# A change to a kernel

A Trainium2 kernel in raw Bass. Each change is traced through the code before it is run; then its result is given, and at the end why.

## The inputs

From the reference program:

~~~python
kernel_name = 'mk_lm_tower_d1_tok_ids768_r4_acb811'
~~~

The reference program's inputs, by name, type and shape:

~~~text
x: int32 [64, 128]
itok_BS_0_1003: int32 [64, 128]
itok_BS_0_5: int32 [64, 128]
mask_BS_i1_0: int32 [64, 128]
L0_tok_problem_table: float32 [12504, 192]
L0_tok_skill_table: float32 [254, 192]
L0_tok_correct_table: float32 [6, 192]
L0_tok_segment_table: float32 [3, 192]
L0_tok_pe: float32 [128, 192]
L0_tok_combine_w: float32 [1, 5]
L0_tok_combine_b: float32 [1]
L0_attn_qkv_w: float32 [2304, 192]
L0_attn_qkv_b: float32 [2304]
L0_attn_proj_w: float32 [192, 768]
L0_attn_proj_b: float32 [192]
L0_ffn_ln1_g: float32 [192]
L0_ffn_ln1_b: float32 [192]
L0_ffn_qkv_w: float32 [192, 576]
L0_ffn_qkv_b: float32 [576]
L0_ffn_proj_w: float32 [192, 192]
L0_ffn_proj_b: float32 [192]
L0_ffn_ln2_g: float32 [192]
L0_ffn_ln2_b: float32 [192]
L0_ffn_gate_w: float32 [192, 8]
L0_ffn_w1: float32 [8, 192, 768]
L0_ffn_b1: float32 [8, 768]
L0_ffn_w2: float32 [8, 768, 192]
L0_ffn_b2: float32 [8, 192]
~~~

## The kernel

This version passes the check below. Parts that the changes do not touch are left out, as marked.

~~~python
from contextlib import ExitStack, contextmanager
import numpy as np
import concourse.bass as bass
from concourse import mybir
F32 = mybir.dt.float32
F16 = mybir.dt.float16
I32 = mybir.dt.int32
U32 = mybir.dt.uint32
ALU = mybir.AluOpType
ACT = mybir.ActivationFunctionType
AX = mybir.AxisListType.X
P = 128
D = 192
DB = D - P
HEADS = 12
HALF = 384
# ... lines 17 to 23 stand in the diff
GROUP = 4
def wait(eng, sem, value):
    if not (isinstance(value, int) and value <= 0):
        eng.wait_ge(sem, value)
def waits_apart(eng, over, *waits):
    waits = [(sem, value if isinstance(value, int) else eng.to_reg(value)) for sem, value in waits]
    eng.wait_ge(*over)
    for sem, value in waits:
        wait(eng, sem, value)
def pipeline(eng, n_seq, turn, alone=1, unroll=2):
    def one_turn(t, place):
        def run(step, behind, *args):
            s = t - behind
            if not isinstance(t, int) or 0 <= s < n_seq:
                step(s, (place - behind) % unroll, *args)
# ... lines 39 to 60 left out
def build(nc, A, out):
    n_seq = A["x"].shape[1]
    S_ALL = n_seq * D
    with ExitStack() as whole:
        def sb(name, shape, dt, ctx=whole):
            return ctx.enter_context(nc.sbuf_tensor(name, shape, dt))
        def sem(name):
            return whole.enter_context(nc.semaphore(name))
# ... lines 69 to 74 left out
        pairs = [whole.enter_context(nc.psum_tensor(f"banks{i}", [P, 2, 512], F32)) for i in range(4)]
# ... lines 76 to 89 left out
def phases(nc, A, out, h_all, ident, ident16, ones_rows, neg_low, half_pow, pairs, sb, sem, n_seq):
    psum = [pairs[i // 2][:, i % 2, :] for i in range(8)]
    with ExitStack() as later:
# ... lines 93 to 95 left out
        given = SecondWeights(kept, sem, n_seq)
# ... lines 97 to 106 left out
def first_attention(nc, A, h_all, ident, ident16, ones_rows, neg_low, half_pow, pairs, given, route, sb, sem, n_seq):
# ... lines 108 to 111 left out
    SCALE = float(HD) ** -0.5 / W2
# ... lines 113 to 128 left out
    rows = [[sb(f"{n}_rows{u}", [P, D], F32) for u in range(2)] for n in ("problem", "skill", "pair")]
# ... lines 130 to 167 left out
    bank_w = [pairs[2][:, u, :] for u in range(2)]
# ... lines 169 to 182 left out
    weights_ready = sem("a_weights_ready")
# ... lines 184 to 225 left out
    with block:
        @block.sync
        def _(sp):
# ... lines 229 to 235 left out
            for m in range(sizes[3]):
                at = n_corr * m
                sp.dma_start(corr_rows[at + 1:at + n_corr, :], tables[2][1:n_corr, :]).then_inc(loaded, 16)
                if m > 0:
                    sp.dma_start(seg_rows[at:at + n_corr, :], tables[3][m, :].partition_broadcast(n_corr)).then_inc(loaded, 16)
# ... lines 241 to 293 left out
        def _(act):
# ... lines 295 to 309 left out
            def take_qk(s, u, j):
                act.wait_ge(part_filled[j], s + 1)
                wait(act, scores_filled[j // 2], s - 1)
                dst, scale = ((q, -SCALE), (k, 1.0))[j % 2]
                nc.scalar.activation(dst[u][:, HALF * (j // 2):HALF * (j // 2 + 1)], bank_w[j % 2][:, 0:HALF], ACT.Copy,
                                     scale=scale).then_inc(qk_ready[j], 1)
# ... lines 316 to 355 left out
        def _(dve):
# ... lines 357 to 454 left out
            def ot_low(t, u, j):
                dve.wait_ge(ot_hi_ready[j], t + 1)
                c = slice(3 * j, 3 * j + 3)
                nc.vector.tensor_tensor(ot_lo[:, c, :].rearrange("p c k -> p (c k)"), bank_o[j][:, 0:HALF],
                                        ot_hi[:, c, :].rearrange("p c k -> p (c k)"), ALU.subtract).then_inc(ot_lo_ready[j], 1)
            def add_output(t, u):
                dve.wait_ge(out_filled, t + 1)
                dve.wait_ge(bias_added, t + 1)
                nc.vector.scalar_tensor_tensor(h_all[:, seq(t)], bank_o[0][:, 0:D], 1.0 / W2, h_all[:, seq(t)],
                                               ALU.mult, ALU.add).then_inc(h_ready, 1)
# ... lines 465 to 468 left out
            dve.wait_ge(weights_ready, 1)
            to_lo(w_qk.a_lo[:], stage[:, 0, :], w_qk.a_hi[:]).then_inc(split_step, 1)
            dve.wait_ge(weights_ready, 2)
            to_lo(w_qk.b_lo[0:DB, :], stage[0:DB, 1, :], w_qk.b_hi[0:DB, :]).then_inc(split_step, 1)
            dve.wait_ge(weights_ready, 5)
# ... lines 474 to 477 left out
            nc.vector.tensor_tensor(bias_out[:], bank_o[0][:, 0:D], bias_out[:], ALU.add).then_inc(split_step, 1)
            dve.wait_ge(weights_ready, 7)
# ... lines 480 to 506 left out
        def _(pe):
# ... lines 508 to 516 left out
            def transpose_y(s, u):
# ... lines 518 to 521 left out
                nc.tensor.transpose(bank_w[0][:, P:2 * P], y[u][:, P:2 * P], ident[:]).then_inc(xt_filled, 1)
# ... lines 523 to 609 left out
class SecondWeights:
# ... lines 611 to 618 left out
        self.norm1 = sb("u_norm1", [P, 4], F32)
        self.norm2 = sb("u_norm2", [P, 4], F32)
        self.bv = sb("u_bv_col", [P, 2], F32)
        self.expert_no = sb("u_expert_no", [P, N_EXP], F32)
        self.token_rows = sb("u_token_rows", [P, n_seq], F32)
        self.loaded = sem("b_loaded")
    def load(self, nc, sp, A, route):
# ... lines 626 to 643 left out
        sp.dma_start(self.expert_no[:], A["expert_no"].partition_broadcast(P)).then_inc(done, 16)
# ... lines 645 to 647 left out
def second_attention(nc, A, h_all, ident, ident16, ones_rows, half_pow, pairs, given, route, mix, table, sb, sem, n_seq):
# ... lines 649 to 652 left out
    SCALE = float(HD) ** -0.5 / (W_SCALE * W_SCALE)
# ... lines 654 to 656 left out
    w_p = given.wp
    w_g = Split(sb, "u_g", N_EXP)
    gain1 = sb("u_gain1", [P, 2], F32)
# ... lines 660 to 662 left out
    bg_hi = sb("u_bg_hi", [33, N_EXP], F16)
    bqk_hi = sb("u_bqk_hi", [97, QK], F16)
    bv = sb("u_bv", [P, 2], F32)
    def ring(name, shape, dt, n=2):
# ... lines 667 to 675 stand in the diff
    xt = ring("u_xt", [P, 4, P], F16)
    q = ring("u_q", [P, CH * P], F32)
    k = ring("u_k", [P, CH * P], F32)
    v_hi = ring("u_v_hi", [P, HEADS, VW], F16)
    v_lo = ring("u_v_lo", [P, HEADS, HD], F16)
    low = ring("u_low", [P, 2, 3], F32)
    prob = ring("u_prob", [P, 2, 3, P], F32)
    pt_hi = ring("u_pt_hi", [P, 2, HALF], F16)
    pt_lo = ring("u_pt_lo", [P, 2, HALF], F16)
# ... lines 685 to 687 left out
    x1 = ring("u_x1_", [P, D], F32)
    stats2 = ring("u_stats2_", [P, 6], F32)
    moments2 = ring("u_moments2_", [P, 2], F32)
    var_eps = ring("u_var_eps", [P, 1], F32)
    rstd2 = ring("u_rstd2_", [P, 1], F32)
    z2 = ring("u_z2_", [P, D], F32)
# ... lines 694 to 708 stand in the diff
    all_ones = sb("u_all_ones", [P, P], F16)
    counted = ring("u_counted", [P, 2, N_EXP], F32)
    place = ring("u_place", [P, N_EXP], F32)
    picked_place = sb("u_picked_place", [P, N_EXP], F32)
    slot_f = ring("u_slot_f", [P, 2], F32)
    slot_now = ring("u_slot_now", [P, 2], I32)
    bank_st = pairs[0:2]
# ... lines 716 to 721 stand in the diff
    hi_ready = sem("b_hi_ready")
    bias_made = sem("b_bias_made")
    bv_made = sem("b_bv_made")
# ... lines 725 to 727 left out
    weights_ready = sem("b_weights_ready")
    consts_ready = sem("b_consts_ready")
    stats1_ready = sem("b_stats1_ready")
# ... lines 731 to 737 stand in the diff
    z_lo_ready = sem("b_z_lo_ready")
    xt_filled = sem("b_xt_filled")
    xt_ready = sem("b_xt_ready")
# ... lines 741 to 759 left out
    x1_ready = sem("b_x1_ready")
    h_ready = sem("b_h_ready")
    stats2_ready = sem("b_stats2_ready")
    moments2_ready = sem("b_moments2_ready")
    eps2_ready = sem("b_eps2_ready")
    rstd2_ready = sem("b_rstd2_ready")
# ... lines 766 to 777 stand in the diff
    e2_ready = sem("b_e2_ready")
    den_ready = sem("b_den_ready")
    gate_ready = sem("b_gate_ready")
    marked = sem("b_marked")
    atf_ready = sem("b_atf_ready")
    picked_ready = sem("b_picked_ready")
# ... lines 784 to 788 left out
    slot_ready = sem("b_slot_ready")
    slot_now_ready = sem("b_slot_now_ready")
    queued = [sem(f"b_queued{u}") for u in range(4)]
# ... lines 792 to 797 stand in the diff
    def capped(t, more):
        return n_seq if isinstance(t, int) and t + more >= n_seq else t + more + 1
    block = nc.Block()
    with block:
        @block.sync
        def _(sp):
# ... lines 804 to 806 left out
            for a in range(TILE // P):
                sp.dma_start(route.total[route.tokens + a * P:route.tokens + (a + 1) * P, :], mix.padding[:, a, 0:D]).then_inc(mix.total_set, 16)
            with sp.Fori(0, n_seq) as t:
                sp.wait_ge(h_ready, t + 1)
                sp.dma_start(route.total[bass.ds(P * t, P), :], h_all[:, seq(t)]).then_inc(mix.total_set, 16)
            table.pad_queues(sp, route, mix)
            for e in range(mix.EARLY):
                sp.wait_ge(mix.lo_ready, 3 * e + 3)
                sp.wait_ge(mix.folded, N_EXP)
                mix.load(sp, A, mix.STAGES + e)
# ... lines 817 to 834 stand in the diff
            def add_x1(t, u):
                pool.wait_ge(x1_ready, t + 1)
                nc.gpsimd.tensor_tensor(h_all[:, seq(t)], h_all[:, seq(t)], x1[u % 2][:], ALU.add).then_inc(h_ready, 1)
            def gap_of(t, u):
                pool.wait_ge(top_ready, t + 1)
# ... lines 840 to 854 stand in the diff
                wait(pool, count_filled, t - 1)
                nc.gpsimd.tensor_tensor(picked_any[u % 2][:], picked[u % 2][:, 0, :], picked[u % 2][:, 1, :], ALU.add).then_inc(any_ready, 1)
            def places(t, u):
                pool.wait_ge(count_out, t + 1)
# ... lines 859 to 893 stand in the diff
                pool.wait_ge(queued[u], 8 * n_seq)
        @block.scalar
        def _(act):
            act.wait_ge(given.loaded, given.LOADS)
            act.wait_ge(gain_ready, 4)
            for w, st, gain in ((w_qk, given.qk, gain1), (w_v, given.v, gain1), (w_g, given.g, gain2)):
                for i, dst in enumerate((w.a_hi, w.b_hi)):
                    nc.scalar.activation(dst[:], st[:, i, :], ACT.Copy, scale=gain[:, i:i + 1]).then_inc(hi_ready, 1)
            def z_high(s, u):
                act.wait_ge(z_ready, s + 1)
# ... lines 904 to 906 left out
            def z2_high(t, u):
                act.wait_ge(z2_ready, t + 1)
                wait(act, queued[u], 8 * (t - u))
# ... lines 910 to 913 left out
            def take_xt(s, u):
# ... lines 915 to 918 left out
                nc.scalar.copy(xt[u % 2][:].rearrange("p c k -> p (c k)"), bank_w[0].bitcast(F16)[:, 0:4 * P]).then_inc(xt_ready, 1)
            def take_q(s, u):
# ... lines 921 to 923 left out
                nc.scalar.activation(q[u % 2][:], bank_w[0][:, 0:HALF], ACT.Copy, scale=-SCALE).then_inc(q_ready, 1)
            def take_k(s, u):
# ... lines 926 to 928 left out
                nc.scalar.activation(k[u % 2][:], bank_w[1][:, 0:HALF], ACT.Copy, scale=1.0).then_inc(k_ready, 1)
            def v_high(s, u):
# ... lines 931 to 933 left out
                nc.scalar.copy(v_hi[u % 2][:, :, 0:HD], bank_w[0][:, 0:D].rearrange("p (h d) -> p h d", d=HD)).then_inc(v_hi_ready, 1)
# ... lines 935 to 950 left out
            def take_xm(t, u):
                act.wait_ge(xm_filled, t + 1)
                wait(act, logits_filled, t)
                nc.scalar.copy(xm[:].rearrange("p k t -> p (k t)"), bank_w[1].bitcast(F16)[:, 0:3 * P]).then_inc(xm_ready, 1)
            def counts(t, u):
                act.wait_ge(count_filled, t + 1)
                wait(act, running_ready, t - 1)
# ... lines 958 to 965 stand in the diff
                run(second_exp, 6)
                run(take_ot, 4)
                run(take_xm, 5)
# ... lines 969 to 980 left out
            pipeline(act, n_seq, turn, AHEAD + 2, 4)
# ... lines 982 to 985 left out
        def _(dve):
# ... lines 987 to 989 left out
            ones = [(o_norm[:, D:D + 1], 1.0)] + [(v_hi[u][:, :, HD:VW], W_SCALE) for u in range(2)]
            ones += [(parts[u][:, NB - 1, i:i + 1], 1.0) for u in range(2) for i in (0, 32)]
            for dst, value in zeros:
                nc.vector.memset(dst, value).then_inc(zeroed, 1)
            dve.wait_ge(zeroed, len(zeros))
            for dst, value in ones:
# ... lines 996 to 1002 stand in the diff
            nc.vector.tensor_tensor(bv[:, 0:1], bank_e[:, 0:1], given.bv[:, 0:1], ALU.add).then_inc(bv_ready, 1)
            nc.vector.tensor_tensor(bv[0:DB, 1:2], bank_e[0:DB, 1:2], given.bv[0:DB, 1:2], ALU.add).then_inc(bv_ready, 1)
            dve.wait_ge(bias_made, 1)
            for r in (64, 96):
                for i in range(2):
                    c = slice(i * HALF, (i + 1) * HALF)
                    nc.vector.tensor_tensor(given.qk_b[r:r + 1, c], bank_w[i][r:r + 1, 0:HALF], given.qk_b[r:r + 1, c], ALU.add
                                            ).then_inc(split_step, 1)
            for r in (0, 32):
                nc.vector.tensor_scalar(bg[r:r + 1, :], bank_o[r:r + 1, 0:N_EXP], W_SCALE, None, ALU.mult).then_inc(split_step, 1)
            dve.wait_ge(split_step, 6)
            for r in (64, 96):
                nc.vector.tensor_scalar(bqk_hi[r:r + 1, :], given.qk_b[r:r + 1, :], W_SCALE, None, ALU.mult).then_inc(split_step, 1)
# ... lines 1016 to 1019 left out
            nc.vector.scalar_tensor_tensor(w_qk.b_lo[96:97, :], given.qk_b[96:97, :], W_SCALE, bqk_hi[96:97, :], ALU.mult,
                                           ALU.subtract).then_inc(split_step, 1)
            nc.vector.tensor_copy(bias_g[0:1, :], bg_hi[0:1, :]).then_inc(split_step, 1)
            nc.vector.tensor_tensor(bias_g[32:33, :], bg[32:33, :], bg_hi[32:33, :], ALU.subtract).then_inc(split_step, 1)
            n_hi = 0
            for w, st, gain in ((w_qk, given.qk, gain1), (w_v, given.v, gain1), (w_g, given.g, gain2)):
                for i, (lo, hi, n) in enumerate(((w.a_lo, w.a_hi, P), (w.b_lo, w.b_hi, P if w is w_g else DB))):
                    n_hi += 1
                    dve.wait_ge(hi_ready, n_hi)
                    nc.vector.scalar_tensor_tensor(lo[0:n, :], st[0:n, i, :], gain[0:n, i:i + 1], hi[0:n, :],
                                                   ALU.mult, ALU.subtract).then_inc(split_step, 1)
            dve.wait_ge(out_bias_made, 1)
            nc.vector.tensor_tensor(w_p[64:65, 1, :], bank_o[64:65, 0:D], given.p_b[64:65, :], ALU.add).then_inc(split_step, 1)
            nc.vector.tensor_scalar(tokens[:], given.token_rows[:], 0.5, -float(TILE), ALU.mult, ALU.add).then_inc(tokens_ready, 1)
            dve.wait_ge(zeroed, len(zeros) + len(ones))
            dve.wait_ge(mix.consts_loaded, mix.CONSTS)
            nc.vector.tensor_scalar(mix.padding[:, :, D], mix.rest[:], 0.5, float(route.tokens), ALU.mult, ALU.add).then_inc(tokens_ready, 1)
            dve.wait_ge(split_step, 21)
            nc.vector.memset(stats1[0][:], 0.0).then_inc(weights_ready, 1)
            dve.wait_ge(weights_ready, 1)
            def first_stats(s, u):
                waits_apart(dve, (weights_ready, 1), (moments1_ready, s - 1))
                nc.vector.bn_stats(stats1[u % 2][:], h_all[:, seq(s)]).then_inc(stats1_ready, 1)
            def first_moments(s, u):
                waits_apart(dve, (weights_ready, 1), (stats1_ready, s + 1), (z_ready, s - 1), (scale1_ready, s - 1))
                nc.vector.bn_aggr(moments1[u % 2][:], stats1[u % 2][:]).then_inc(moments1_ready, 1)
            def make_z(s, u):
                dve.wait_ge(scale1_ready, s + 1)
                wait(dve, x1_ready, s - 3)
                wait(dve, z_lo_ready, s - 3)
                nc.vector.tensor_scalar(z[u][:], h_all[:, seq(s)], moments1[u % 2][:, 0:1], scale1[u % 2][:, 1:2],
                                        ALU.subtract, ALU.mult).then_inc(z_ready, 1)
            def z_low(s, u):
                dve.wait_ge(z_hi_ready, s + 1)
                hi, lo = hi_lo(u)
                nc.vector.tensor_tensor(lo, z[u][:], hi, ALU.subtract).then_inc(z_lo_ready, 1)
            def v_low(s, u):
                dve.wait_ge(v_hi_ready, s + 1)
                nc.vector.tensor_tensor(v_lo[u % 2][:], bank_w[0][:, 0:D].rearrange("p (h d) -> p h d", d=HD),
                                        v_hi[u % 2][:, :, 0:HD], ALU.subtract).then_inc(v_lo_ready, 1)
# ... lines 1060 to 1065 left out
            def pt_low(t, u, j):
                dve.wait_ge(pt_hi_ready[j], t + 1)
                nc.vector.tensor_tensor(pt_lo[j][:], bank_st[j][:, :, 0:HALF], pt_hi[j][:], ALU.subtract).then_inc(pt_lo_ready[j], 1)
            o_view = bank_o[:, 0:HEADS * VW].rearrange("p (h d) -> p h d", d=VW)
            def row_sums(t, u):
# ... lines 1071 to 1073 left out
                nc.vector.reciprocal(recip[:], o_view[:, :, HD]).then_inc(recip_ready, 1)
# ... lines 1075 to 1079 left out
            def make_x1(t, u):
                dve.wait_ge(out_filled, t + 1)
                dve.wait_ge(undo_ready, t + 1)
                wait(dve, h_ready, t - 1)
                nc.vector.scalar_tensor_tensor(x1[u % 2][:], z[u][:], undo[u][:, 0:1], bank_e[:, 0:D], ALU.mult, ALU.add
                                               ).then_inc(x1_ready, 1)
            def second_stats(t, u):
                waits_apart(dve, (weights_ready, 1), (x1_ready, t + 1), (moments2_ready, t - 1))
                nc.vector.bn_stats(stats2[u % 2][:], x1[u % 2][:]).then_inc(stats2_ready, 1)
            def second_moments(t, u):
                waits_apart(dve, (weights_ready, 1), (stats2_ready, t + 1), (z2_ready, t - 1))
                nc.vector.bn_aggr(moments2[u % 2][:], stats2[u % 2][:]).then_inc(moments2_ready, 1)
            def make_z2(t, u):
                w = u % 2
                dve.wait_ge(rstd2_ready, t + 1)
                wait(dve, z2_lo_ready, t - 1)
                nc.vector.tensor_scalar(z2[w][:], x1[w][:], moments2[w][:, 0:1], rstd2[w][:, 0:1],
                                        ALU.subtract, ALU.mult).then_inc(z2_ready, 1)
            def z2_low(t, u):
                dve.wait_ge(z2_hi_ready, t + 1)
                row = rows[u][:, 0:D].bitcast(F16)
# ... lines 1101 to 1127 stand in the diff
                wait(dve, slot_now_ready, t - 1)
                for i in range(2):
                    wait(dve, slot_ready, 2 * t + i)
                    nc.vector.tensor_tensor_reduce(picked_place[:], picked[w][:, i, :], place[w][:], 1.0, 0.0, ALU.mult, ALU.add,
# ... lines 1132 to 1143 stand in the diff
                run(normalise, 7)
                run(make_z2, 8)
                run(pt_low, 6, 1)
                run(pt_low, 6, 0)
# ... lines 1148 to 1154 left out
            pipeline(dve, n_seq, turn, AHEAD + 2, 4)
            dve.wait_ge(running_ready, n_seq)
            dve.wait_ge(mix.folded, N_EXP)
            nc.vector.tensor_tensor(mix.b1[:], bank_e[:, 2 * P:2 * P + N_EXP * HC], mix.b1_raw[:], ALU.add)
# ... lines 1159 to 1162 left out
        def _(pe):
            def mm(dst, lhsT, rhs, start, stop):
                return nc.tensor.matmul(dst, lhsT, rhs, start=start, stop=stop)
            pe.wait_ge(given.loaded, given.LOADS)
            ln1_b, ln2_b = given.norm1, given.norm2
            for c, m in ((0, P), (1, DB)):
                d = slice(c * P, c * P + m)
                mm(bank_e[0:m, c:c + 1], given.v[:, 0, d], ln1_b[:, 1:2], True, False)
                last = mm(bank_e[0:m, c:c + 1], given.v[0:DB, 1, d], ln1_b[0:DB, 3:4], False, True)
            last.then_inc(bv_made, 1)
            for r in (64, 96):
                for i in range(2):
                    c = slice(i * HALF, (i + 1) * HALF)
                    mm(bank_w[i][r:r + 1, 0:HALF], ln1_b[:, 1:2], given.qk[:, 0, c], True, False)
                    mm(bank_w[i][r:r + 1, 0:HALF], ln1_b[0:DB, 3:4], given.qk[0:DB, 1, c], False, True)
            for r in (0, 32):
                mm(bank_o[r:r + 1, 0:N_EXP], ln2_b[:, 1:2], given.g[:, 0, :], True, False)
                last = mm(bank_o[r:r + 1, 0:N_EXP], ln2_b[0:DB, 3:4], given.g[0:DB, 1, :], False, True)
            last.then_inc(bias_made, 1)
            pe.wait_ge(bv_ready, 2)
            pe.wait_ge(split_step, 6)
# ... lines 1184 to 1190 stand in the diff
                dst = bank_w[0].bitcast(F16)
                x = parts[u % 2]
                for i, b in ((0, 0), (1, 3)):
                    nc.tensor.transpose(dst[:, i * P:(i + 1) * P], x[:, b:b + 2, :].rearrange("p c k -> p (c k)"), ident16[:])
                for i, b in ((2, 2), (3, 2), (2, 5), (3, 6)):
                    r = slice(0, DB) if b == 2 else slice(DB, P)
# ... lines 1197 to 1200 left out
            def project(s, u, i):
                if i == 0:
                    pe.wait_ge(xt_ready, s + 1)
# ... lines 1204 to 1210 stand in the diff
                    col = slice((CH * i + c) * P, (CH * i + c + 1) * P)
                    dst = bank_w[i][:, c * P:(c + 1) * P]
                    for n, (x_part, w_part) in enumerate(w_qk.passes(*first, col, c_)):
                        last = mm(dst, w_part, x_part, n == 0, n == 4)
                last.then_inc((q_filled, k_filled)[i], 1)
            def project_v(s, u):
                pe.wait_ge(q_ready, s + 1)
                first, c_ = x_parts(u)
                for n, (x_part, w_part) in enumerate(w_v.passes(*first, slice(0, D), c_)):
                    last = mm(bank_w[0][:, 0:D], x_part, w_part, n == 0, n == 4)
# ... lines 1221 to 1254 left out
            def fold(t, u):
                if isinstance(t, int) and FOLD_AT <= t < FOLD_AT + N_EXP:
                    wait(pe, x1_ready, t)
                    mix.fold(nc, pe, bank_e, given.norm2, t - FOLD_AT)
            def transpose_o(t, u):
                pe.wait_ge(o_ready, t + 1)
                wait(pe, x1_ready, t)
                transpose_x(bank_e, o_norm).then_inc(ot_filled, 1)
            def project_out(t, u):
                pe.wait_ge(ot_ready, t + 1)
                mm(bank_e[:, 0:D], ot[:, 0:P], w_p[:, 0, :], True, False)
                mm(bank_e[:, 0:D], ot[:, P:2 * P], w_p[:, 1, :], False, True).then_inc(out_filled, 1)
# ... lines 1267 to 1273 stand in the diff
                    last = nc.tensor.transpose(dst[:, k * P:(k + 1) * P], rows[u][:, k * DB:(k + 1) * DB].bitcast(F16), ident16[:])
                last.then_inc(xm_filled, 1)
            def gate_logits(t, u):
                pe.wait_ge(xm_ready, t + 1)
                for n, (x_part, w_part) in enumerate(w_g.passes(xm[:, 0, :], xm[:, 1, :], xm[:, 2, :], slice(0, N_EXP))):
                    mm(bank_w[1][:, LOGITS], x_part, w_part, n == 0, False)
# ... lines 1280 to 1286 stand in the diff
                mm(bank_w[1][:, at0 + N_EXP:at0 + 2 * N_EXP], all_ones[:], picked_any[u % 2][:], True, True).then_inc(count_filled, 1)
            def turn(run):
                run(project_v, 1)
# ... lines 1290 to 1306 left out
            pe.wait_ge(x1_ready, n_seq)
# ... lines 1308 to 1310 left out
        self.tokens = n_seq * P
# ... lines 1312 to 1316 left out
class Mixture:
    STAGES = 5
    EARLY = 2
    AHEAD = N_EXP - STAGES
# ... lines 1321 to 1371 left out
    CONSTS = 16 * 6
    def split_high(self, nc, act, e):
        act.wait_ge(self.raw_loaded[e % self.STAGES], self.loads(e))
        u, c = e % self.STAGES, slice(e * HID, (e + 1) * HID)
        nc.scalar.activation(self.w1.a_hi[:, c], self.raw1[u][:, 0, :], ACT.Copy, scale=self.gain[:, 0:1]).then_inc(self.hi_ready, 1)
        nc.scalar.activation(self.w1.b_hi[:, c], self.raw1[u][:, 1, :], ACT.Copy, scale=self.gain[:, 1:2]).then_inc(self.hi_ready, 1)
        nc.scalar.activation(self.w2_hi[:, e * HC:(e + 1) * HC, :], self.raw2[u][:], ACT.Copy, scale=W_SCALE).then_inc(self.hi_ready, 1)
    def split_low(self, nc, dve, e):
        u, c, cc = e % self.STAGES, slice(e * HID, (e + 1) * HID), slice(e * HC, (e + 1) * HC)
        dve.wait_ge(self.hi_ready, 3 * e + 3)
        nc.vector.scalar_tensor_tensor(self.w1.a_lo[:, c], self.raw1[u][:, 0, :], self.gain[:, 0:1], self.w1.a_hi[:, c],
                                       ALU.mult, ALU.subtract).then_inc(self.lo_ready, 1)
        nc.vector.scalar_tensor_tensor(self.w1.b_lo[:, c], self.raw1[u][:, 1, :], self.gain[:, 1:2], self.w1.b_hi[:, c],
                                       ALU.mult, ALU.subtract).then_inc(self.lo_ready, 1)
        nc.vector.scalar_tensor_tensor(self.w2_lo[:, cc, :], self.raw2[u][:], W_SCALE, self.w2_hi[:, cc, :],
                                       ALU.mult, ALU.subtract).then_inc(self.lo_ready, 1)
# ... lines 1388 to 1396 left out
class TileTable:
# ... lines 1398 to 1431 left out
    def make(self, nc, dve, route, mix, bank, spread_out):
# ... lines 1433 to 1445 left out
        nc.vector.tensor_scalar(self.first_start[:], mix.start[:], 1.0 - TILE, None, ALU.add).then_inc(self.prepared, 1)
# ... lines 1447 to 1473 left out
    def spread(self, nc, pe, bank, spread_out, ident):
# ... lines 1475 to 1478 left out
def experts(nc, A, ident, ident16, half_pow, psum, route, mix, table, out, sb, sem):
# ... lines 1480 to 1482 left out
    META = D
    def ring(name, shape, dt, n=2):
        return [sb(f"{name}{u}", shape, dt) for u in range(n)]
# ... lines 1486 to 1488 left out
    is_first = sb("is_first", [P, A2], F32)
    more = sb("more", [P, A2], F32)
    gate = ring("gate", [P, A2], F32, 4)
# ... lines 1492 to 1502 left out
    more_ready = sem("c_more_ready")
    dest_ready = sem("c_dest_ready")
    meta_ready = sem("c_meta_ready")
# ... lines 1506 to 1526 left out
    with block:
        @block.sync
        def _(sp):
            sp.wait_ge(table_ready, 3)
            def load(j, u):
# ... lines 1532 to 1535 left out
                wait(sp, meta_ready, j - 1)
# ... lines 1537 to 1552 left out
        def _(pool):
            def targets(j, u):
                waits_apart(pool, (table_ready, 3), (x_loaded[u % 2], 8 * (j - u % 2) + 16), (y_stored, 32 * (j - 3)))
                nc.gpsimd.tensor_copy(dest[u][:], x_rows[u % 2][:, :, META]).then_inc(dest_ready, 1)
            def scatter(j, u):
                waits_apart(pool, (table_ready, 3), (dest_ready, j + 1), (y_ready, j + 1), (y_stored, 32 * j))
                for a in range(A2):
                    nc.gpsimd.indirect_dma_start(
                        out=route.total, out_offset=bass.IndirectOffsetOnAxis(ap=dest[u][:, a:a + 1].bitcast(U32), axis=0),
                        in_=y_out[u % 2][:, a, :], in_offset=None, compute_op=ALU.add).then_inc(y_stored, 16)
# ... lines 1563 to 1568 left out
        def _(act):
# ... lines 1570 to 1584 left out
            def gelu(j, u, c):
# ... lines 1586 to 1588 left out
                nc.scalar.activation(hf[c][:], bank_h[(HC * u + c) % DEPTH][:, 0:TILE], ACT.Gelu,
                                     bias=mix.b1[:, bass.ds(expert[u] * HC + c, 1)], scale=1.0 / W_SCALE).then_inc(gelu_ready, 1)
# ... lines 1591 to 1609 left out
            act.dma_start(out_rows[HALF_OUT:route.tokens, :].rearrange("(p k) d -> p (k d)", p=P),
                          route.total[HALF_OUT:route.tokens, :].rearrange("(p k) d -> p (k d)", p=P)).then_inc(out_stored, 16)
            act.wait_ge(out_stored, 32)
        @block.vector
        def _(dve):
# ... lines 1615 to 1619 left out
            def h_low(j, u, c):
                dve.wait_ge(h_hi_ready, j * HC + c + 1)
                nc.vector.tensor_tensor(h_lo[c][:], hf[c][:], h_hi[c][:], ALU.subtract).then_inc(h_lo_ready, 1)
            def gates_of(j, u):
                x = x_rows[u % 2]
                waits_apart(dve, (table_ready, 3), (x_loaded[u % 2], 8 * (j - u % 2) + 16))
# ... lines 1626 to 1634 stand in the diff
                nc.vector.scalar_tensor_tensor(y_sum[:], bank_y[u % 2][:, 0:A2 * D].rearrange("p (a d) -> p a d", d=D), 1.0 / W_SCALE,
                                               mix.b2[:, bass.ds(expert[u], 1), :].to_broadcast([P, A2, D]), ALU.mult, ALU.add
                                               ).then_inc(y_sum_ready, 1)
            def gate_y(j, u):
                dve.wait_ge(y_sum_ready, j + 1)
                dve.wait_ge(meta_ready, j + 1)
                wait(dve, y_stored, 32 * (j - 1))
                nc.vector.tensor_tensor(y_out[u % 2][:], y_sum[:], gate[u][:].unsqueeze(2).to_broadcast([P, A2, D]), ALU.mult
# ... lines 1643 to 1746 left out
~~~

## The check

Each version is built for the chip and then run in the instruction-level simulator with its race detector on. The run must end, and the outputs must be finite and agree with the reference within bounds. A version can fail by a data race, a semaphore race, a deadlock, NaN or inf, wrong values, a read of memory that it has not written, or a refusal by the build. The simulator fills memory that was never written with NaN and refuses most reads of bytes that still belong to an earlier tile.

## Change 1, to the kernel above

~~~diff
--- before.py
+++ after.py
@@ -17,7 +17,7 @@
 W_SCALE = 64.0
 LN_EPS = 1e-5
 N_EXP = 8
-ROW = D + 4
+ROW = D + 5
 HID = 768
 HC = HID // P
 TILE = 256
@@ -667,9 +667,8 @@
         return [sb(f"{name}{u}", shape, dt) for u in range(n)]
     stats1 = ring("u_stats1_", [P, 6], F32)
     moments1 = ring("u_moments1_", [P, 2], F32)
-    spread = ring("u_spread", [P, 2], F32)
-    scale1 = ring("u_scale1_", [P, 2], F32)
-    back = ring("u_back", [P, 1], F32)
+    spread = ring("u_spread", [P, 3], F32)
+    scale1 = ring("u_scale1_", [P, 3], F32)
     undo = ring("u_undo", [P, 1], F32, 4)
     z = ring("u_z", [P, D], F32, 4)
     parts = ring("u_parts", [P, NB, DB], F16)
@@ -694,15 +693,12 @@
     rows = ring("u_rows", [P, ROW], F32, 4)
     xm = sb("u_xm", [P, 3, P], F16)
     tokens = sb("u_tokens", [P, n_seq], F32)
-    first_gate = sb("u_first_gate", [P, 1], F32)
-    logits = sb("u_logits", [P, N_EXP], F32)
     top = sb("u_top", [P, 8], F32)
     at = sb("u_at", [P, 8], U32)
-    atf = sb("u_atf", [P, 2], F32)
     gap = sb("u_gap", [P, 1], F32)
-    e2 = sb("u_e2", [P, 1], F32)
     den = sb("u_den", [P, 1], F32)
-    both_pow = sb("u_both_pow", [P, 2], F32)
+    offset = sb("u_offset", [P, 3], F32)
+    powers = sb("u_powers", [P, 3], F32)
     picked = ring("u_picked", [P, 2, N_EXP], F32)
     picked_any = ring("u_picked_any", [P, N_EXP], F16)
     before = sb("u_before", [P, P], F16)
@@ -716,6 +712,7 @@
     bank_w = [pairs[2][:, u, :] for u in range(2)]
     bank_o, bank_e = (pairs[3][:, u, :] for u in range(2))
     LOGITS = slice(2 * P, 2 * P + N_EXP)
+    NUMBERS, FIRST, SECOND = slice(D + 1, D + 3), slice(D + 3, D + 4), slice(D + 4, D + 5)
     COUNTS = slice(2 * P + 2 * N_EXP, 2 * P + 4 * N_EXP)
     zeroed = sem("b_zeroed")
     gain_ready = sem("b_gain_ready")
@@ -731,7 +728,6 @@
     moments1_ready = sem("b_moments1_ready")
     spread_ready = sem("b_spread_ready")
     scale1_ready = sem("b_scale1_ready")
-    back_ready = sem("b_back_ready")
     undo_ready = sem("b_undo_ready")
     z_ready = sem("b_z_ready")
     z_hi_ready = sem("b_z_hi_ready")
@@ -766,12 +762,10 @@
     z2_ready = sem("b_z2_ready")
     z2_hi_ready = sem("b_z2_hi_ready")
     z2_lo_ready = sem("b_z2_lo_ready")
-    first_gate_ready = sem("b_first_gate_ready")
     tokens_ready = sem("b_tokens_ready")
     xm_filled = sem("b_xm_filled")
     xm_ready = sem("b_xm_ready")
     logits_filled = sem("b_logits_filled")
-    logits_out = sem("b_logits_out")
     top_ready = sem("b_top_ready")
     at_ready = sem("b_at_ready")
     gap_ready = sem("b_gap_ready")
@@ -792,6 +786,7 @@
     def seq(s):
         return bass.ts(s, D)
     AHEAD = 3
+    CONSTS = 6
     FOLD_AT = 3
     def hi_lo(u):
         return (parts[u % 2][:, b:b + 3, :].rearrange("p c k -> p (c k)") for b in (0, 3))
@@ -817,18 +812,14 @@
         @block.gpsimd
         def _(pool):
             def first_scale(s, u):
-                waits_apart(pool, (consts_ready, 3), (moments1_ready, s + 1), (z_ready, s - 1))
-                nc.gpsimd.tensor_scalar(spread[u % 2][:, 0:1], moments1[u % 2][:, 1:2], LN_EPS, None, ALU.add).then_inc(spread_ready, 1)
-                nc.gpsimd.tensor_scalar(spread[u % 2][:, 1:2], moments1[u % 2][:, 1:2], 1.0 + LN_EPS, LN_EPS * LN_EPS, ALU.mult, ALU.add
-                                        ).then_inc(spread_ready, 1)
-                pool.wait_ge(spread_ready, 2 * s + 2)
-                nc.gpsimd.tensor_tensor(scale1[u % 2][:], spread[u % 2][:], both_pow[:], ALU.pow).then_inc(scale1_ready, 1)
-                waits_apart(pool, (consts_ready, 3), (scale1_ready, s + 1), (x1_ready, s - 3))
-                nc.gpsimd.tensor_tensor(back[u % 2][:], spread[u % 2][:, 1:2], scale1[u % 2][:, 1:2], ALU.mult).then_inc(back_ready, 1)
-                pool.wait_ge(back_ready, s + 1)
-                nc.gpsimd.tensor_tensor(undo[u][:], back[u % 2][:], scale1[u % 2][:, 0:1], ALU.mult).then_inc(undo_ready, 1)
+                waits_apart(pool, (consts_ready, CONSTS), (moments1_ready, s + 1), (z_ready, s - 1))
+                nc.gpsimd.tensor_scalar(spread[u % 2][:], offset[:], moments1[u % 2][:, 1:2], None, ALU.add).then_inc(spread_ready, 1)
+                pool.wait_ge(spread_ready, s + 1)
+                nc.gpsimd.tensor_tensor(scale1[u % 2][:], spread[u % 2][:], powers[:], ALU.pow).then_inc(scale1_ready, 1)
+                waits_apart(pool, (consts_ready, CONSTS), (scale1_ready, s + 1), (x1_ready, s - 3))
+                nc.gpsimd.tensor_tensor(undo[u][:], scale1[u % 2][:, 2:3], scale1[u % 2][:, 0:1], ALU.mult).then_inc(undo_ready, 1)
             def second_scale(t, u):
-                waits_apart(pool, (consts_ready, 3), (moments2_ready, t + 1), (z2_ready, t - 1))
+                waits_apart(pool, (consts_ready, CONSTS), (moments2_ready, t + 1), (z2_ready, t - 1))
                 nc.gpsimd.tensor_scalar(var_eps[u % 2][:], moments2[u % 2][:, 1:2], LN_EPS, None, ALU.add).then_inc(eps2_ready, 1)
                 pool.wait_ge(eps2_ready, t + 1)
                 nc.gpsimd.tensor_tensor(rstd2[u % 2][:], var_eps[u % 2][:], half_pow[:], ALU.pow).then_inc(rstd2_ready, 1)
@@ -840,15 +831,16 @@
                 wait(pool, e2_ready, t)
                 nc.gpsimd.tensor_tensor(gap[:], top[:, 1:2], top[:, 0:1], ALU.subtract).then_inc(gap_ready, 1)
             def expert_numbers(t, u):
-                waits_apart(pool, (consts_ready, 3), (at_ready, t + 1), (picked_ready, 2 * t))
-                nc.gpsimd.tensor_copy(atf[:], at[:, 0:2]).then_inc(atf_ready, 1)
+                waits_apart(pool, (consts_ready, CONSTS), (at_ready, t + 1), (queued[u], 8 * (t - u)))
+                nc.gpsimd.tensor_copy(rows[u][:, NUMBERS], at[:, 0:2]).then_inc(atf_ready, 1)
+            def take_token(t, u):
+                waits_apart(pool, (consts_ready, CONSTS), (queued[u], 8 * (t - u)))
+                nc.gpsimd.tensor_copy(rows[u][:, D:D + 1], tokens[:, bass.ds(t, 1)]).then_inc(marked, 1)
             def one_hot(t, u):
                 w = u % 2
-                waits_apart(pool, (consts_ready, 3), (atf_ready, t + 1), (slot_ready, 2 * t - 2), (queued[u], 8 * (t - u)))
-                nc.gpsimd.tensor_copy(rows[u][:, D:D + 1], tokens[:, bass.ds(t, 1)]).then_inc(marked, 1)
-                nc.gpsimd.tensor_copy(rows[u][:, D + 1:D + 2], atf[:, 0:1]).then_inc(marked, 1)
+                waits_apart(pool, (consts_ready, CONSTS), (atf_ready, t + 1), (slot_ready, 2 * t - 2))
                 for i in range(2):
-                    nc.gpsimd.tensor_scalar(picked[w][:, i, :], given.expert_no[:], atf[:, i:i + 1], None, ALU.is_equal
+                    nc.gpsimd.tensor_scalar(picked[w][:, i, :], given.expert_no[:], rows[u][:, D + 1 + i:D + 2 + i], None, ALU.is_equal
                                             ).then_inc(picked_ready, 1)
             def either(t, u):
                 pool.wait_ge(picked_ready, 2 * t + 2)
@@ -859,35 +851,44 @@
                 wait(pool, running_ready, t)
                 wait(pool, slot_ready, 2 * t - 2)
                 nc.gpsimd.tensor_tensor(place[u % 2][:], counted[u % 2][:, 0, :], route.running[:], ALU.add).then_inc(place_ready, 1)
+            def count_up(t, u):
                 pool.wait_ge(place_ready, t + 1)
                 nc.gpsimd.tensor_tensor(route.running[:], route.running[:], counted[u % 2][:, 1, :], ALU.add).then_inc(running_ready, 1)
+            def take_slots(t, u):
+                w = u % 2
+                waits_apart(pool, (consts_ready, CONSTS), (slot_ready, 2 * t + 2), (queued[(u + 2) % 4], 8 * (t - 2 - (u + 2) % 4) + 32))
+                nc.gpsimd.tensor_copy(slot_now[w][:], slot_f[w][:]).then_inc(slot_now_ready, 1)
             def enqueue(t, u):
                 w = u % 2
-                waits_apart(pool, (consts_ready, 3), (slot_ready, 2 * t + 2), (queued[(u + 2) % 4], 8 * (t - 2 - (u + 2) % 4) + 32))
-                nc.gpsimd.tensor_copy(slot_now[w][:], slot_f[w][:]).then_inc(slot_now_ready, 1)
-                waits_apart(pool, (consts_ready, 3), (slot_now_ready, t + 1), (marked, 2 * t + 2), (z2_lo_ready, t + 1),
-                            (gate_ready, 2 * t + 2))
+                waits_apart(pool, (consts_ready, CONSTS), (slot_now_ready, t + 1), (marked, t + 1), (z2_lo_ready, t + 1), (e2_ready, t + 1),
+                            (gate_ready, t + 1))
                 for i in range(2):
                     nc.gpsimd.indirect_dma_start(
                         out=route.x_queue, out_offset=bass.IndirectOffsetOnAxis(ap=slot_now[w][:, i:i + 1].bitcast(U32), axis=0),
                         in_=rows[u][:, :], in_offset=None).then_inc(queued[u], 16)
-            nc.gpsimd.memset(both_pow[:], -0.5).then_inc(consts_ready, 1)
+            nc.gpsimd.memset(offset[:], LN_EPS * LN_EPS / (1.0 + LN_EPS)).then_inc(consts_ready, 1)
+            nc.gpsimd.memset(powers[:], -0.5).then_inc(consts_ready, 1)
             nc.gpsimd.memset(all_ones[:], 1.0).then_inc(consts_ready, 1)
-            pool.wait_ge(consts_ready, 2)
+            pool.wait_ge(consts_ready, 3)
+            nc.gpsimd.memset(offset[:, 0:1], LN_EPS).then_inc(consts_ready, 1)
+            nc.gpsimd.memset(powers[:, 2:3], 0.5).then_inc(consts_ready, 1)
             nc.gpsimd.affine_select(out=before[:], in_=all_ones[:], compare_op=ALU.is_gt, fill=0.0, base=0,
                                     pattern=[[1, P]], channel_multiplier=-1).then_inc(consts_ready, 1)
             pool.wait_ge(given.loaded, given.LOADS)
             pool.wait_ge(tokens_ready, 2)
-            pool.wait_ge(consts_ready, 3)
+            pool.wait_ge(consts_ready, CONSTS)
             def turn(run):
                 run(add_x1, 5)
                 run(first_scale, 0)
                 run(second_scale, 4)
                 run(expert_numbers, 5)
                 run(gap_of, 5)
+                run(take_token, 5)
                 run(one_hot, 5)
                 run(places, 6)
+                run(count_up, 6)
                 run(either, 5)
+                run(take_slots, 7)
                 run(enqueue, 7)
             pipeline(pool, n_seq, turn, AHEAD + 2, 4)
             for u in range(4):
@@ -958,8 +959,8 @@
                 nc.scalar.copy(counted[u % 2][:].rearrange("p a e -> p (a e)"), bank_w[1][:, COUNTS]).then_inc(count_out, 1)
             def second_exp(t, u):
                 act.wait_ge(gap_ready, t + 1)
-                wait(act, gate_ready, 2 * t)
-                nc.scalar.activation(e2[:], gap[:], ACT.Exp).then_inc(e2_ready, 1)
+                wait(act, queued[u], 8 * (t - u))
+                nc.scalar.activation(rows[u][:, SECOND], gap[:], ACT.Exp, scale=1.0 / W_SCALE).then_inc(e2_ready, 1)
             act.wait_ge(weights_ready, 1)
             def turn(run):
                 run(v_high, 2)
@@ -996,7 +997,7 @@
                 nc.vector.memset(dst, value).then_inc(zeroed, 1)
             dve.wait_ge(given.loaded, given.LOADS)
             for i in range(2):
-                nc.vector.tensor_scalar(gain1[:, i:i + 1], given.norm1[:, 2 * i:2 * i + 1], W_SCALE, None, ALU.mult).then_inc(gain_ready, 1)
+                nc.vector.tensor_scalar(gain1[:, i:i + 1], given.norm1[:, 2 * i:2 * i + 1], W_SCALE * (1.0 + LN_EPS) ** -0.5, None, ALU.mult).then_inc(gain_ready, 1)
                 nc.vector.tensor_scalar(gain2[:, i:i + 1], given.norm2[:, 2 * i:2 * i + 1], W_SCALE, None, ALU.mult).then_inc(gain_ready, 1)
             dve.wait_ge(gain_ready, 4)
             dve.wait_ge(bv_made, 1)
@@ -1101,27 +1102,19 @@
                 nc.vector.tensor_tensor(row[:, P:2 * P], z2[u % 2][:, 0:P], row[:, 0:P], ALU.subtract)
                 nc.vector.tensor_tensor(row[:, 2 * P + DB:3 * P], z2[u % 2][:, P:D], row[:, 2 * P:2 * P + DB], ALU.subtract
                                         ).then_inc(z2_lo_ready, 1)
-            def take_logits(t, u):
-                dve.wait_ge(logits_filled, t + 1)
-                wait(dve, at_ready, t)
-                nc.vector.tensor_scalar(logits[:], bank_w[1][:, LOGITS], 1.0 / W_SCALE, None, ALU.mult).then_inc(logits_out, 1)
+            logits = bank_w[1][:, LOGITS]
             def largest(t, u):
-                waits_apart(dve, (weights_ready, 1), (logits_out, t + 1), (gap_ready, t))
-                nc.vector.max(top[:], logits[:]).then_inc(top_ready, 1)
+                waits_apart(dve, (weights_ready, 1), (logits_filled, t + 1), (gap_ready, t))
+                nc.vector.max(top[:], logits).then_inc(top_ready, 1)
             def largest_at(t, u):
                 waits_apart(dve, (weights_ready, 1), (top_ready, t + 1), (atf_ready, t))
-                nc.vector.max_index(at[:], top[:], logits[:]).then_inc(at_ready, 1)
+                nc.vector.max_index(at[:], top[:], logits).then_inc(at_ready, 1)
+            def both(t, u):
+                waits_apart(dve, (weights_ready, 1), (e2_ready, t + 1), (gate_ready, t))
+                nc.vector.tensor_scalar(den[:], rows[u][:, SECOND], 1.0, None, ALU.add).then_inc(den_ready, 1)
             def gates(t, u):
-                waits_apart(dve, (weights_ready, 1), (e2_ready, t + 1), (first_gate_ready, t))
-                nc.vector.tensor_scalar(den[:], e2[:], 1.0, None, ALU.add).then_inc(den_ready, 1)
-                dve.wait_ge(den_ready, t + 1)
-                wait(dve, gate_ready, 2 * t)
-                nc.vector.reciprocal(first_gate[:], den[:]).then_inc(first_gate_ready, 1)
-                dve.wait_ge(first_gate_ready, t + 1)
-                wait(dve, queued[u], 8 * (t - u))
-                nc.vector.tensor_tensor(rows[u][:, D + 2:D + 3], first_gate[:], e2[:], ALU.mult).then_inc(gate_ready, 1)
-                dve.wait_ge(gate_ready, 2 * t + 1)
-                nc.vector.tensor_tensor(rows[u][:, D + 3:ROW], first_gate[:], rows[u][:, D + 2:D + 3], ALU.subtract).then_inc(gate_ready, 1)
+                waits_apart(dve, (weights_ready, 1), (den_ready, t + 1), (queued[u], 8 * (t - u)))
+                nc.vector.reciprocal(rows[u][:, FIRST], den[:]).then_inc(gate_ready, 1)
             def slots(t, u):
                 w = u % 2
                 dve.wait_ge(place_ready, t + 1)
@@ -1132,12 +1125,12 @@
                                                    slot_f[w][:, i:i + 1]).then_inc(slot_ready, 1)
             def turn(run):
                 run(make_x1, 8)
-                run(take_logits, 9)
                 run(second_stats, 8)
                 run(largest, 9)
                 run(second_moments, 8)
                 run(largest_at, 9)
                 run(slots, 11)
+                run(both, 10)
                 run(gates, 10)
                 run(row_sums, 7)
                 run(make_z, 4)
@@ -1184,7 +1177,7 @@
             mm(bank_o[64:65, 0:D], bv[:, 0:1], w_p[:, 0, :], True, False)
             mm(bank_o[64:65, 0:D], bv[0:DB, 1:2], w_p[0:DB, 1, :], False, True).then_inc(out_bias_made, 1)
             pe.wait_ge(weights_ready, 1)
-            pe.wait_ge(consts_ready, 3)
+            pe.wait_ge(consts_ready, CONSTS)
             def transpose_z(s, u):
                 pe.wait_ge(z_lo_ready, s + 1)
                 wait(pe, v_lo_ready, s)
@@ -1204,7 +1197,7 @@
                 else:
                     pe.wait_ge(xt_ready, s + 1)
                     wait(pe, k_ready, s)
-                    wait(pe, logits_out, s - AHEAD)
+                    wait(pe, at_ready, s - AHEAD)
                     wait(pe, count_out, s - AHEAD - 1)
                 first, c_ = x_parts(u)
                 for c in range(CH):
@@ -1267,7 +1260,7 @@
             def transpose_z2(t, u):
                 pe.wait_ge(z2_lo_ready, t + 1)
                 pe.wait_ge(k_ready, capped(t, AHEAD))
-                wait(pe, logits_out, t)
+                wait(pe, at_ready, t)
                 wait(pe, count_out, t - 1)
                 dst = bank_w[1].bitcast(F16)
                 for k in range(3):
@@ -1280,7 +1273,7 @@
                 mm(bank_w[1][:, LOGITS], ones_rows[:], bias_g[:], False, True).then_inc(logits_filled, 1)
             def count(t, u):
                 pe.wait_ge(any_ready, t + 1)
-                pe.wait_ge(logits_out, capped(t, 1))
+                pe.wait_ge(at_ready, capped(t, 1))
                 wait(pe, count_out, t)
                 at0 = COUNTS.start
                 mm(bank_w[1][:, at0:at0 + N_EXP], before[:], picked_any[u % 2][:], True, True)
@@ -1626,9 +1619,9 @@
                 nc.vector.tensor_tensor(is_first[:], x[:, :, META + 1], t_e[:, bass.ds(j, 1)].to_broadcast([P, A2]), ALU.is_equal
                                         ).then_inc(first_known, 1)
                 dve.wait_ge(first_known, j + 1)
-                nc.vector.tensor_tensor(more[:], x[:, :, META + 3], is_first[:], ALU.mult).then_inc(more_ready, 1)
+                nc.vector.tensor_tensor(more[:], x[:, :, META + 4], is_first[:], ALU.max).then_inc(more_ready, 1)
                 dve.wait_ge(more_ready, j + 1)
-                nc.vector.tensor_tensor(gate[u][:], x[:, :, META + 2], more[:], ALU.add).then_inc(meta_ready, 1)
+                nc.vector.tensor_tensor(gate[u][:], x[:, :, META + 3], more[:], ALU.mult).then_inc(meta_ready, 1)
             def add_b2(j, u):
                 dve.wait_ge(chunk_used, HC * j + HC)
                 wait(dve, y_ready, j)
~~~

### Trace

1. Inventory, in diff order.
 - `ROW` goes from 196 to 197 floats.
 - `spread` and `scale1` become [P, 3] and `back` goes.
 - `first_gate`, `logits`, `atf`, `e2` and `both_pow` go; `offset` and `powers` [P, 3] arrive.
 - `NUMBERS`, `FIRST` and `SECOND` name row columns 193:195, 195 and 196.
 - `back_ready`, `first_gate_ready` and `logits_out` go; `CONSTS = 6` arrives.
 - Pool: `first_scale` shrinks, `expert_numbers` writes the row, and `take_token`, `count_up` and `take_slots` are split out. Enqueue's waits change.
 - ACT: `second_exp` writes `rows[u][:, SECOND]` with scale 1/64.
 - DVE: `gain1` gets a factor; `max` and `max_index` read PSUM; `both` and `gates` are split.
 - PE: three `logits_out` waits become `at_ready`.
 - Experts: the gate is column 195 times max(column 196, is_first).

2. Constants. Three memsets bring `consts_ready` to 3, and `pool.wait_ge(consts_ready, 3)` orders the two column memsets after the full ones and `affine_select` after `all_ones`. Two column memsets plus the select give 6, equal to `CONSTS`. `offset` ends as (eps, c, c) with c = eps²/(1+eps), and `powers` as (-0.5, -0.5, 0.5). The loop starts after `pool.wait_ge(consts_ready, CONSTS)`.

3. LayerNorm arithmetic. The old column 1 was var(1+eps)+eps² = (1+eps)(var+c). The new scale is therefore larger by (1+eps)^0.5, and `gain1` carries `(1.0 + LN_EPS) ** -0.5`, which cancels it in `w_qk` and `w_v`. The bias terms use `given.qk` and `given.v` without the gain. `undo` = (var+c)^0.5 · (var+eps)^-0.5, so z·undo is (h−mean)/sqrt(var+eps), as before.

4. Is `scale1[u % 2]` overwritten at s while `undo` of s−2 still reads it? The pow at s is behind `pool.wait_ge(spread_ready, s + 1)`, and that increment comes from an instruction queued after `undo` of s−2. The Trainium skill's GPSIMD and tensor-engine pages describe each Q7 core as a strict FIFO and completion as joining all eight cores, so the wait covers the older read. DVE's read at s−2 is covered by `(z_ready, s - 1)`. `undo[u]`, four deep, waits `x1_ready` s−3, which is make_x1 of s−4. At s=0 and 1 the waits are at or below zero.

5. Do DVE's longer reads of `bank_w[1]` meet another engine? After logits of t, the next users are count(t−1), project k(t+4) and transpose_z2(t+1). Count(t−1) waits `at_ready` ≥ `capped(t-1, 1)` = t+1. K(t+4) waits `at_ready` ≥ (t+4)−3 = t+1. Transpose(t+1) waits `at_ready` ≥ t+1. Each requires largest_at(t) to be complete. K(t+3) is already out by `k_ready` ≥ `capped(t, 3)` = t+4. ACT reads this bank only after those PE writes. At t = n−1 count waits for n_seq, which the last largest_at supplies. No bank overlap remains.

6. Operands: VectorE may read fp32 PSUM, `max` has eight elements, and `max_index` has one PSUM input beside `top` in SBUF. The PSUM page allows one PSUM tensor input. Scaling by 64 preserves order, and the exp divides the gap by 64.

7. Does largest(t+1) overwrite `top` before largest_at(t) has read it, now that `take_logits` and its `at_ready` wait are gone? `logits_filled` t+2 needs transpose_z2(t+1), which waited `at_ready` t+1. `gap_ready` t+1 covers the Pool reader. `at` is held by `(atf_ready, t)`. `gap` is held by Pool's `e2_ready` t.

8. Could moving PE's waits from the copy to largest_at make a cycle? Count(t) needs largest_at(t+1), which needs logits(t+1), gap_of(t) and expert_numbers(t). ACT runs second_exp with lag 6 before take_xm with lag 5, so take_xm(t+1) already follows second_exp(t), which needs gap_of(t); on Pool expert_numbers(t) precedes gap_of(t). Hence logits(t+1) already imply both. The other DVE work before largest_at, second_stats and second_moments, waits only on DVE's own earlier results. No new edge closes a loop.

9. Are row bytes reused too early? Each use of ring slot u adds 32 to `queued[u]`: at t=0..3 the target is 0, at t=4 with u=0 it is 32, at t=9 with u=1 it is 64. `expert_numbers`, `take_token`, `second_exp` and `gates` all wait `8 * (t - u)`. These waits add no cycle: z2_high(t) waits on the same value and precedes logits(t), hence second_exp(t); likewise expert_numbers(t) follows `at_ready` of t. Take_token follows expert_numbers on Pool.

10. Is the row complete when sent? Columns 0:192 come with `z2_lo_ready`; 192 with `(marked, t + 1)`, now one per turn; 195 with `(gate_ready, t + 1)`; 196 with `(e2_ready, t + 1)`. For 193:195 enqueue has no direct wait, but one_hot(t), earlier on Pool, waited `(atf_ready, t + 1)`. All 197 columns are written. New increments of `queued[u]` come only after these waits, so ACT's and DVE's waits on it are ordered with them by `e2_ready` and `gate_ready`.

11. `den`: both(t) waits `gate_ready` t, so gates(t−1) has read it; gates(t) waits `den_ready` t+1. Column 196 of t−4 was read by `both`, then gates, then enqueue, then `queued`, before ACT rewrites it.

12. Split Pool steps: count_up follows places directly and waits `place_ready`; ACT's counts waits `running_ready` t−1. `take_slots` keeps the wait on slot t−2's DMA, whose target at t=2, u=2 is 8·0+32 = 32, the two copies of t=0. Enqueue then waits `slot_now_ready` t+1.

13. Expert gate: e2 ≤ 1, so max(e2, 1) = 1 for the first expert and max(e2, 0) = e2 for the second. Times 1/(1+e2) this gives both softmax gates. META+1 is still the first expert's number, META+3 and META+4 match `FIRST` and `SECOND`. The padding fill and `x_rows` allocation are not printed; the row width growth is only four bytes each.

14. Weighing: no printed line leaves an unordered access, a missing count or a changed value. The riskiest new access is `max_index` reading `bank_w[1]` directly, closed by `wait(pe, at_ready, t)` and its two siblings. Left-out uses of removed names or `consts_ready` cannot be checked. The forecast is that the version passes.

Verdict before the run: it passes the check (chance of passing: 88 in 100).

### Result

The version passed the check.

## Why change 1 passed

A near version deadlocked:

~~~text
DeadlockException: Deadlock detected!
simulate(): machine quiescent with 22 timeline(s) still parked — deadlock:
  core 0 I-3084: parked on SemWait { wait: SyncWait { sync_type: semaphore, id: 109, ant_name: Some("mix_folded"), wait_mode: sem_ge_imm, wait_value: Some(1), wait_reg: None }, receive_overhead_ns: 0 }
  core 0 I-3255: parked on SemWait { wait: SyncWait { sync_type: semaphore, id: 128, ant_name: Some("b_consts_ready"), wait_mode: sem_ge_imm, wait_value: Some(6), wait_reg: None }, receive_overhead_ns: 35 }
[cut]
~~~

From that version to this one:

~~~diff
--- before.py
+++ after.py
@@ -870,5 +870,5 @@
             nc.gpsimd.memset(powers[:], -0.5).then_inc(consts_ready, 1)
             nc.gpsimd.memset(all_ones[:], 1.0).then_inc(consts_ready, 1)
-            pool.wait_ge(consts_ready, CONSTS)
+            pool.wait_ge(consts_ready, 3)
             nc.gpsimd.memset(offset[:, 0:1], LN_EPS).then_inc(consts_ready, 1)
             nc.gpsimd.memset(powers[:, 2:3], 0.5).then_inc(consts_ready, 1)
~~~

The change raises the count of `consts_ready` to six. Pool makes all six increments itself: three full memsets, then `memset(offset[:, 0:1], ...)`, `memset(powers[:, 2:3], ...)` and `affine_select`. A wait standing between the two groups can ask for at most three. The passing line asks for exactly that: `pool.wait_ge(consts_ready, 3)`. It still orders the column memsets after the full ones and the select after `all_ones`. The later `pool.wait_ge(consts_ready, CONSTS)` stands after all six, so it can be met.

The near version has `CONSTS` in the middle wait. Pool then stops at value 3, waiting for 6, with the three missing increments queued behind that wait on its own stream. The message shows it: I-3255 is parked on `b_consts_ready` with `wait_value: Some(6)`. The engine is not named, and PE also waits `consts_ready, CONSTS`, so I-3255 is likely one of the two. Either would be starved by the same stop. I-3084, parked on `mix_folded`, is likely downstream, since folding runs inside PE's pipeline behind its `consts_ready` wait.

The rule comes from the code's increment count and the message: an in-order stream cannot pass a wait whose increments it issues later.

On a chip. No chip run of this version is shown, and a pass in the simulator leaves that open.

The trace in hindsight. The forecast was right. Step 2 decided it: it counted three increments before the middle wait and six before the `CONSTS` wait.

Step 8 is false in "The other DVE work before largest_at, second_stats and second_moments, waits only on DVE's own earlier results": `run(make_x1, 8)` also comes before `largest_at`, and `make_x1` waits on `out_filled`, `undo_ready` and `h_ready`, which other engines raise. Its conclusion that no cycle arises stands in this simulation, which ended.

Steps 13 and 14 left the padding fill, the `x_rows` allocation and unprinted uses of removed names open; the pass settles these for this simulation.

To carry over. When a change adds increments to a setup semaphore and replaces its literal targets with one total, count for each wait the increments that can arrive before it, above all where the same engine issues the remaining ones after the wait.
